# A change to a kernel

A Trainium2 kernel in raw Bass. Each change is traced through the code before it is run; then its result is given, and at the end why.

## The inputs

From the reference program:

~~~python
kernel_name = 'mk_xattn_ffn_d1_seqx_r8_7d802f'
~~~

The reference program's inputs, by name, type and shape:

~~~text
x: float32 [8, 56, 128]
ctx_768: float32 [8, 1500, 96]
L0_xattn_Wq: float32 [128, 512]
L0_xattn_Wk: float32 [96, 512]
L0_xattn_Wv: float32 [96, 512]
L0_xattn_Wout: float32 [512, 128]
L0_xattn_bout: float32 [128]
L0_ffn_clip_x: float32 [1]
L0_ffn_clip_down: float32 [1]
L0_ffn_w_gate: float32 [352, 128]
L0_ffn_w_up: float32 [352, 128]
L0_ffn_w_down: float32 [128, 352]
~~~

## The kernel

This version passes the check below. Parts that the changes do not touch are left out, as marked.

~~~python
import concourse.bass as bass
from concourse import mybir
from contextlib import ExitStack
F32 = mybir.dt.float32
F32R = mybir.dt.float32r
BF16 = mybir.dt.bfloat16
ACT = mybir.ActivationFunctionType
ALU = mybir.AluOpType
AX = mybir.AxisListType
B, S, D = 8, 56, 128
M, C = 1500, 96
H, DH = 8, 64
F = 352
KT = 125
T = M // KT
HQ = H * S
G = 4
GQ = HQ // G
MC = 500
NM = M // MC
CHUNKS = G * NM
PAIRS = B // 2
TOK = 2 * S
ALLTOK = B * S
LAG = 3
CTX_STEPS = (4, 6, 7, 9)
CHUNK_PLAN = (0, 2, 1, 2, 1, 2, 1, 2, 1)
FIRST_CHUNK_PLAN = (0, 0, 2, 2, 1, 2, 2, 1, 2)
DVE_HEADS = 2
RING = 4
SCALE = DH ** -0.5
EPS = 1e-5
QMAX = 127.0
ROUND = 1.5 * 2.0 ** 23
FT = [(0, 128), (128, 128), (256, 96)]
def program(nc, x_d, ctxT_d, ctx_d, wqT_d, wkT_d, wvT_d, wout_d, bout_d, clipx_d, clipd_d,
            wg_d, wu_d, wd_d, out_d):
    stack = ExitStack()
    with stack:
        def sb(name, shape, dt=F32):
            return stack.enter_context(nc.sbuf_tensor(name, shape, dt))
        def ps(name, cols=512, dt=F32):
            return stack.enter_context(nc.psum_tensor(name, [128, cols], dt))
        def sem(name):
            return stack.enter_context(nc.semaphore(name))
        ident = sb("ident", [128, 128])
# ... lines 47 to 66 left out
        xh = sb("xh", [TOK, PAIRS, D])
# ... lines 68 to 92 left out
        wt2 = sb("wt2", [128, 6 * D + F], BF16)
        wgT, wuT = sb("wgT", [D, F], BF16), sb("wuT", [D, F], BF16)
        wdT = sb("wdT", [128, 3, D], BF16)
        wmax = sb("wmax", [128, 7])
        wscale, winv = sb("wscale", [128, 7]), sb("winv", [128, 7])
        xmax = sb("xmax", [TOK, PAIRS])
        xmax1 = sb("xmax1", [TOK, 1])
        xs = sb("xs", [128, 3])
        xscale = sb("xscale", [128, 6])
        xhT = sb("xhT", [D, ALLTOK])
        xt1, xt2 = sb("xt1", [D, ALLTOK]), sb("xt2", [D, ALLTOK], BF16)
        xq = sb("xq", [D, ALLTOK], BF16)
        silu = sb("silu", [128, 3, ALLTOK])
        hh = sb("hh", [128, 3, ALLTOK])
        hmax = sb("hmax", [128, 3])
        hmax1 = sb("hmax1", [128, 1])
        hs = sb("hs", [128, 3])
        ht1, ht2 = sb("ht1", [128, 3, ALLTOK]), sb("ht2", [128, 3, ALLTOK], BF16)
        hq = sb("hq", [128, 3, ALLTOK], BF16)
        x1T, y = sb("x1T", [D, ALLTOK]), sb("y", [D, ALLTOK])
        warm = sb("warm", [1, 2])
        filler = sb("filler", [128, 1], BF16)
        q_full = [buf[0:C, j, S:ALLTOK] for buf in (silu, hh, ht1) for j in range(3)]
        p_s = [ps(f"p_s{i}") for i in range(2)]
        p_m = ps("p_m", NM * 512)
        p_o = [ps(f"p_o{i}") for i in range(2)]
        p_x = ps("p_x")
        p_mb = [p_m[:, 512 * i:512 * i + 512] for i in range(NM)]
        q_banks = [p_s[0], p_s[1], p_o[0], p_o[1]]
        g_banks = [p_s[0], p_s[1], p_x]
        u_banks = p_mb
        names = """x_loaded qk_loaded vo_loaded bias_loaded ffn_loaded ident_made consts_made
            ln_step pow_made xn_made xnT_made xnT_copied wqk_made wqk_copied wvo_made wvo_copied
            q_made q_hi_made q_lo_made ones_made q_copied
            ctxT_hi_made ctxT_lo_made ctx_hi_made ctx_lo_made
            max_scored chunk_max_made max_made scored exp_made lo_made pv_done norm_step attn_made
            projected x1_made ln2_step veps2_made pow2_made xh_made
            w_step w_step2 warm_made first_q_made first_q_lo_made last_q_lo_made filler_made row_made w_quantised wT_made wT_copied clip_exp clip_step
            xhT_made xhT_copied xmax_step xmax3_step xscale_made xmax_spread x_quantised gate_made up_made silu_made h_step
            hmax_ready hmax_spread h_step2 q_full_made last_attn_made x1T_made x1T_copied h_quantised y_made y_step out_stored act_warm""".split()
        sems = {n: sem(n) for n in names}
        s = type("Sems", (), sems)
        ctxT_loaded = [sem(f"ctxT_loaded{p}") for p in range(2)]
        ctx_loaded = [sem(f"ctx_loaded{p}") for p in range(2)]
        max_moved = [sem(f"max_moved{p}") for p in range(2)]
        block = stack.enter_context(nc.Block())
        def batches(eng, batch):
            batch(0, 0, 0, True, False)
            with eng.Fori(1, PAIRS) as i:
                batch(2 * i - 1, 1, i - 1, False, False)
                batch(2 * i, 0, i, False, False)
            batch(B - 1, 1, PAIRS - 1, False, True)
        @block.sync
        def _(sp):
            def load_ctx(b, par, half):
                sp.dma_start(ctxT_in[par][:, :], ctxT_d[bass.ds(b, 1), :, :].rearrange("o c m -> (o c) m"))\
                    .then_inc(ctxT_loaded[par], 16)
                sp.dma_start(ctx_in[par][:, :, :].rearrange("k t c -> k (t c)"),
                             ctx_d[bass.ds(b, 1), :, :].rearrange("o k n -> (o k) n"))\
                    .then_inc(ctx_loaded[par], 16)
            def move_max(b, par):
                for g in range(G):
                    sp.wait_ge(s.max_made, G * b + g + 1)
                    sp.dma_start(q_now[par][C:C + 1, g * GQ:(g + 1) * GQ].bitcast(F32),
                                 maxima[par][:, g:g + 1]).then_inc(max_moved[par], 16)
            sp.dma_start(x_in[:, :, :], x_d).then_inc(s.x_loaded, 16)
            sp.dma_start(wqT[:, :, :], wqT_d).then_inc(s.qk_loaded, 16)
            load_ctx(0, 0, 0)
            sp.wait_ge(s.qk_loaded, 32)
            load_ctx(1, 1, 0)
            sp.dma_start(wg[:, 0:2, :], wg_d[0:256, :].rearrange("(t p) h -> p t h", p=128)).then_inc(s.ffn_loaded, 16)
            sp.dma_start(wg[0:96, 2, :], wg_d[256:F, :]).then_inc(s.ffn_loaded, 16)
            sp.dma_start(wu[:, 0:2, :], wu_d[0:256, :].rearrange("(t p) h -> p t h", p=128)).then_inc(s.ffn_loaded, 16)
            sp.dma_start(wu[0:96, 2, :], wu_d[256:F, :]).then_inc(s.ffn_loaded, 16)
            sp.dma_start(wd[:, :], wd_d).then_inc(s.ffn_loaded, 16)
            def load_second_next(b, par, half):
                sp.wait_ge(s.ctxT_lo_made, b + 1)
                sp.wait_ge(s.ctx_lo_made, b + 1)
                load_ctx(b + 2, par, half)
            load_second_next(0, 0, 0)
            move_max(1, 1)
            with sp.Fori(1, PAIRS - 1) as i:
                load_second_next(2 * i - 1, 1, i)
                move_max(2 * i, 0)
                load_second_next(2 * i, 0, i)
                move_max(2 * i + 1, 1)
            load_second_next(B - 3, 1, 0)
            move_max(B - 2, 0)
            move_max(B - 1, 1)
            sp.wait_ge(s.y_step, 2)
            sp.dma_start(out_d, y[:, :]).then_inc(s.out_stored, 16)
            sp.wait_ge(s.out_stored, 16)
        @block.gpsimd
        def _(pool):
            pool.memset(ident[:, :], 0.0).then_inc(s.ident_made, 1)
            pool.wait_ge(s.ident_made, 1)
            pool.memset(minus_half[:, :], -0.5).then_inc(s.consts_made, 1)
            pool.wait_ge(s.consts_made, 1)
            pool.affine_select(out=ident[:, :], in_=ident[:, :], compare_op=ALU.not_equal, fill=1.0,
                               base=0, pattern=[[-1, 128]], channel_multiplier=1).then_inc(s.ident_made, 1)
            pool.wait_ge(s.ident_made, 2)
            pool.tensor_copy(ident16[:, :], ident[:, :]).then_inc(s.ident_made, 1)
            pool.wait_ge(s.ident_made, 3)
            def ones(p):
                pool.memset(ctxT_hi[p][C:C + 1, :].bitcast(F32), -1.0).then_inc(s.ones_made, 1)
                pool.wait_ge(s.ones_made, 2 * p + 1)
                pool.memset(ctx_hi[p][:, :, C:D].bitcast(F32), 1.0).then_inc(s.ones_made, 1)
                pool.wait_ge(s.ones_made, 2 * p + 2)
            ones(0)
            pool.wait_ge(s.ln_step, 3)
            pool.tensor_tensor(rstd[:, :], veps[:, :], minus_half[:, :], ALU.pow).then_inc(s.pow_made, 1)
            pool.wait_ge(s.pow_made, 1)
            ones(1)
            pool.wait_ge(s.ctxT_hi_made, 1)
            pool.tensor_tensor(ctxT_lo[0][:, :], ctxT_in[0][:, :], ctxT_hi[0][0:C, :], ALU.subtract)\
                .then_inc(s.ctxT_lo_made, 1)
            for h in range(H - DVE_HEADS):
                pool.wait_ge(s.q_full_made, h + 1)
                pool.tensor_tensor(q_lo[:, 1:B, h * S:(h + 1) * S],
                                   q_full[h].rearrange("p (b i) -> p b i", i=S),
                                   q_hi[:, 1:B, h * S:(h + 1) * S], ALU.subtract).then_inc(s.q_lo_made, 1)
            def batch(b, par, half, first, last):
                for t in range(T):
                    n = T * b + t
                    k = t % RING
                    pool.wait_ge(s.exp_made, 2 * n + 2)
                    pool.tensor_tensor(e_lo[:, k, :], e_full[:, k, :], e_hi[:, k, :], ALU.subtract)\
                        .then_inc(s.lo_made, 1)
                    if not first and not last and par == 0 and t == 8:
                        pool.wait_ge(s.veps2_made, half)
                        pool.tensor_tensor(rstd2[:, :], veps2[:, :], minus_half[:, 0:1], ALU.pow)\
                            .then_inc(s.pow2_made, 1)
            batches(pool, batch)
            pool.wait_ge(s.veps2_made, PAIRS)
            pool.tensor_tensor(rstd2[:, :], veps2[:, :], minus_half[:, 0:1], ALU.pow).then_inc(s.pow2_made, 1)
        @block.scalar
        def _(act):
# ... lines 230 to 242 left out
            act.wait_ge(s.xnT_made, 1)
            act.activation(xnT[:, 0:TOK], p_mb[2][:, 0:TOK], ACT.Copy).then_inc(s.xnT_copied, 1)
            for g in range(G):
                act.wait_ge(s.first_q_made, g + 1)
                act.activation(q_now[0][0:C, g * GQ:(g + 1) * GQ], q_banks[g][0:C, 0:GQ], ACT.Copy)\
                    .then_inc(s.q_copied, 1)
            act.wait_ge(s.xnT_made, 2)
            act.activation(xnT[:, TOK:ALLTOK], p_x[:, TOK:ALLTOK], ACT.Copy).then_inc(s.xnT_copied, 1)
            act.wait_ge(s.bias_loaded, 48)
            act.activation(sig127[:, :], clips[:, :], ACT.Exp, scale=-1.0).then_inc(s.clip_exp, 1)
            def row_copy(k, cols):
                act.wait_ge(s.row_made, k + 1)
                act.activation(q_now[0][C:C + 1, cols], p_x[C:C + 1, cols], ACT.Copy)\
                    .then_inc(max_moved[0], 8 * G)
            for h in range(H):
# ... lines 258 to 264 left out
                if h < H - DVE_HEADS:
                    act.activation(q_full[h], q_psum, ACT.Copy).then_inc(s.q_full_made, 1)
            act.wait_ge(s.q_hi_made, H)
            def copy_q(b, par):
                act.activation(q_now[par][0:C, :], q_hi[:, bass.ds(b, 1), :].rearrange("c o n -> c (o n)"),
                               ACT.Copy).then_inc(s.q_copied, 1)
            def split_ctx_hi(b, par, half, part):
                if part == 0:
                    act.wait_ge(ctx_loaded[par], 16 * half + 16)
                tiles = slice(part * 3, part * 3 + 3)
                act.activation(ctx_hi[par][:, tiles, 0:C], ctx_in[par][:, tiles, :], ACT.Copy)\
                    .then_inc(s.ctx_hi_made, 1)
            def batch(b, par, half, first, last):
                if not last and not first:
                    copy_q(b + 1, 1 - par)
                for t in range(T):
                    n = T * b + t
                    k = t % RING
                    if first and t == 1:
                        copy_q(b + 1, 1 - par)
                    if first and t in (2, 6):
                        part = t // 4
                        act.wait_ge(s.wvo_made, part + 1)
                        act.activation(wvo[:, 4 * part:4 * part + 4, :],
                                       p_x[0:C, 0:4 * D].rearrange("p (h c) -> p h c", c=D), ACT.Copy)\
                            .then_inc(s.wvo_copied, 1)
                    if not last and t in CTX_STEPS:
                        split_ctx_hi(b + 1, 1 - par, half + par, CTX_STEPS.index(t))
                    act.wait_ge(s.scored, n + 1)
                    if not (first and t < RING):
                        act.wait_ge(s.pv_done, n - RING + 1)
                    act.activation(e_hi[:, k, :], p_s[t % 2][0:KT, 0:HQ], ACT.Exp, scale=SCALE)\
                        .then_inc(s.exp_made, 1)
                    act.activation(e_full[:, k, :], p_s[t % 2][0:KT, 0:HQ], ACT.Exp, scale=SCALE)\
                        .then_inc(s.exp_made, 1)
            batches(act, batch)
            act.activation(warm[:, :], sig127[0:1, :], ACT.Silu).then_inc(s.act_warm, 1)
            act.wait_ge(s.xhT_made, 1)
            act.activation(xhT[:, :], p_s[1][:, 0:ALLTOK], ACT.Copy).then_inc(s.xhT_copied, 1)
            act.wait_ge(s.x1T_made, 1)
            act.activation(x1T[:, :], p_s[0][:, 0:ALLTOK], ACT.Copy).then_inc(s.x1T_copied, 1)
            act.wait_ge(s.xscale_made, 1)
            for f, (f0, fn) in enumerate(FT):
                act.wait_ge(s.gate_made, f + 1)
                act.activation(silu[0:fn, f, :], g_banks[f][0:fn, 0:ALLTOK], ACT.Silu,
                               scale=xscale[0:fn, f:f + 1]).then_inc(s.silu_made, 1)
        @block.vector
        def _(dve):
            dve.memset(filler[:, :], 0.0).then_inc(s.filler_made, 1)
            dve.memset(warm[:, :], 0.0).then_inc(s.warm_made, 1)
            dve.memset(hmax[:, :], 0.0)
            dve.memset(wmax[:, :], 1.0).then_inc(s.w_step, 1)
            dve.wait_ge(s.x_loaded, 16)
            for p in range(PAIRS):
                last = dve.bn_stats(stats[:, p, :], x_in[:, p, :])
            last.then_inc(s.ln_step, 1)
            dve.wait_ge(s.ln_step, 1)
            for p in range(PAIRS):
                last = dve.bn_aggr(mv[:, p, :], stats[:, p, :])
            last.then_inc(s.ln_step, 1)
            dve.wait_ge(s.ln_step, 2)
            dve.tensor_scalar(veps[:, :], mv[:, :, 1], EPS, None, ALU.add).then_inc(s.ln_step, 1)
            dve.wait_ge(s.ln_step, 3)
            dve.wait_ge(s.pow_made, 1)
            newton(dve, rstd[:, :], nt[:, :], veps[:, :], s.ln_step, 3)
            def split_ctxT_hi(b, par, half, first=False):
                dve.wait_ge(ctxT_loaded[par], 16 * half + 16)
                if not first:
                    dve.wait_ge(s.scored, T * (b - 1))
                dve.tensor_copy(ctxT_hi[par][0:C, :], ctxT_in[par][:, :]).then_inc(s.ctxT_hi_made, 1)
            for p in range(PAIRS):
                if p == 1:
                    split_ctxT_hi(0, 0, 0, True)
                dve.tensor_scalar(xn[:, p, :], x_in[:, p, :], mv[:, p, 0:1], rstd[:, p:p + 1],
                                  ALU.subtract, ALU.mult).then_inc(s.xn_made, 1)
            def split_ctxT_lo(b, par):
                dve.wait_ge(s.ctxT_hi_made, b + 1)
                dve.tensor_tensor(ctxT_lo[par][:, :], ctxT_in[par][:, :], ctxT_hi[par][0:C, :], ALU.subtract)\
                    .then_inc(s.ctxT_lo_made, 1)
            def split_ctx_lo(b, par):
                dve.wait_ge(s.ctx_hi_made, 4 * (b + 1))
                dve.tensor_tensor(ctx_lo[par][:, :, :], ctx_in[par][:, :, :], ctx_hi[par][:, :, 0:C],
                                  ALU.subtract).then_inc(s.ctx_lo_made, 1)
            def chunk(b, c):
                dve.wait_ge(s.max_scored, CHUNKS * b + c + 1)
                dve.reduce_max(chunk_max[:, c // NM, c % NM:c % NM + 1], p_mb[c % NM][0:GQ, 0:MC], AX.X)\
                    .then_inc(s.chunk_max_made, 1)
            def group(b, par, g):
                dve.wait_ge(s.chunk_max_made, CHUNKS * b + NM * g + NM)
                dve.reduce_max(maxima[par][:, g:g + 1], chunk_max[:, g, :], AX.X).then_inc(s.max_made, 1)
            def first_q_lo(g):
                dve.wait_ge(s.q_copied, g + 1)
                cols = slice(g * GQ, (g + 1) * GQ)
                dve.tensor_tensor(q_lo[:, 0, cols], q_banks[g][0:C, 0:GQ], q_now[0][0:C, cols], ALU.subtract)\
                    .then_inc(s.first_q_lo_made, 1)
# ... lines 360 to 371 left out
            for h in range(H - DVE_HEADS, H):
                dve.wait_ge(s.q_hi_made, h + 1)
                heads_q = slice(h * S, (h + 1) * S)
                dve.tensor_tensor(q_lo[:, 1:B, heads_q],
                                  q_banks[h % 4][0:C, S:ALLTOK].rearrange("p (b i) -> p b i", i=S),
                                  q_hi[:, 1:B, heads_q], ALU.subtract).then_inc(s.last_q_lo_made, 1)
            def normalise(b, par, step):
                done = 5 * b
                if step == 0:
                    dve.wait_ge(s.pv_done, T * b + T)
                    dve.transpose(den_t[:, :], p_o[par][C:128, 0:HQ]).then_inc(s.norm_step, 1)
                elif step == 1:
                    dve.wait_ge(s.norm_step, done + 1)
                    dve.reciprocal(inv_t[0:32, :], den_t[:, :].rearrange("p (k j) -> p k j", j=32)[:, :, 0])\
                        .then_inc(s.norm_step, 1)
                elif step == 2:
                    dve.wait_ge(s.norm_step, done + 2)
                    dve.tensor_copy(inv_t[32:64, :], inv_t[0:32, :]).then_inc(s.norm_step, 1)
                    dve.tensor_copy(inv_t[64:96, :], inv_t[0:32, :]).then_inc(s.norm_step, 1)
                elif step == 3:
                    dve.wait_ge(s.norm_step, done + 4)
                    dve.transpose(inv[:, :], inv_t[:, :].unsqueeze(2).to_broadcast([C, HQ // 32, 32]))\
                        .then_inc(s.norm_step, 1)
                else:
                    dve.wait_ge(s.norm_step, done + 5)
                    dve.tensor_tensor(attn[:, :, par, :], p_o[par][0:C, 0:HQ].rearrange("p (h i) -> p h i", i=S),
                                      inv[:, :].rearrange("p (h i) -> p h i", i=S), ALU.mult)\
                        .then_inc(s.attn_made, 1)
# ... lines 400 to 413 left out
            def residual(p, step):
# ... lines 415 to 427 left out
                else:
                    dve.wait_ge(s.ln2_step, 6 * p + 2)
                    dve.tensor_scalar(veps2[:, :], mv2[:, 1:2], EPS, None, ALU.add).then_inc(s.veps2_made, 1)
            def layernorm2(p):
                dve.wait_ge(s.pow2_made, p + 1)
                newton(dve, rstd2[:, :], nt2[:, :], veps2[:, :], s.ln2_step, 6 * p + 2)
                dve.tensor_scalar(xh[:, bass.ds(p, 1), :].rearrange("t o n -> t (o n)"), x1_now[:, :],
                                  mv2[:, 0:1], rstd2[:, :], ALU.subtract, ALU.mult).then_inc(s.xh_made, 1)
            def quantise_weights():
                dve.wait_ge(s.ffn_loaded, 80)
                for k, w in ((0, wg), (3, wu)):
                    dve.reduce_max(wmax[:, k:k + 2], w[:, 0:2, :], AX.X, apply_absolute_value=True)
                    dve.reduce_max(wmax[0:96, k + 2:k + 3], w[0:96, 2, :], AX.X, apply_absolute_value=True)
                dve.reduce_max(wmax[:, 6:7], wd[:, :], AX.X, apply_absolute_value=True).then_inc(s.w_step, 1)
                dve.wait_ge(s.w_step, 2)
                dve.tensor_scalar(wscale[:, :], wmax[:, :], 1.0 / QMAX, None, ALU.mult).then_inc(s.w_step, 1)
                dve.wait_ge(s.w_step, 3)
                dve.reciprocal(winv[:, :], wscale[:, :]).then_inc(s.w_step, 1)
                dve.wait_ge(s.w_step, 4)
                jobs = [(w[0:fn, f, :], q[0:fn, f, :], winv[0:fn, k + f:k + f + 1], slice((k + f) * D, (k + f + 1) * D))
                        for k, w, q in ((0, wg, wg_q), (3, wu, wu_q)) for f, (_, fn) in enumerate(FT)]
                jobs += [(wd[:, :], wd_q[:, :], winv[:, 6:7], slice(6 * D, 6 * D + F))]
                for w, q, r, cols in jobs:
                    dve.tensor_scalar(wt1[0:w.shape[0], cols], w, r, ROUND, ALU.mult, ALU.add).then_inc(s.w_step, 1)
                for n, (w, q, r, cols) in enumerate(jobs):
                    fn = w.shape[0]
                    dve.wait_ge(s.w_step, 5 + n)
                    dve.tensor_scalar(wt2[0:fn, cols], wt1[0:fn, cols], ROUND, QMAX, ALU.subtract, ALU.min)\
                        .then_inc(s.w_step2, 1)
                for n, (w, q, r, cols) in enumerate(jobs):
                    dve.wait_ge(s.w_step2, 1 + n)
                    dve.tensor_scalar(q, wt2[0:w.shape[0], cols], -QMAX - 1, None, ALU.max)\
                        .then_inc(s.w_quantised, 1)
            def copy_weights():
                src = p_x[:, :].bitcast(BF16)
                for k, dst in enumerate((wgT[:, :], wuT[:, :], wdT[:, :, :])):
                    dve.wait_ge(s.wT_made, k + 1)
                    if k < 2:
                        dve.tensor_copy(dst, src[:, 0:F]).then_inc(s.wT_copied, 1)
                    else:
                        dve.tensor_copy(dst[:, 0:2, :], src[:, 0:2 * D].rearrange("p (f n) -> p f n", n=D))
                        dve.tensor_copy(dst[0:96, 2, :], src[0:96, 2 * D:3 * D]).then_inc(s.wT_copied, 1)
            def batch(b, par, half, first, last):
                nxt, nhalf = b + 1, half + par
                if not last and not first:
                    split_ctxT_hi(nxt, 1 - par, nhalf)
                split_ctx_lo(b, par)
                if first:
                    dve.wait_ge(s.bias_loaded, 48)
                    dve.tensor_tensor(xb[:, :, :], x_in[:, :, :],
                                      bout[:, :].unsqueeze(1).to_broadcast([TOK, PAIRS, D]), ALU.add)
                    dve.wait_ge(s.clip_exp, 1)
                    dve.tensor_scalar(sig127[:, :], sig127[:, :], 1.0, QMAX, ALU.add, ALU.mult)\
                        .then_inc(s.clip_step, 1)
                    dve.wait_ge(s.clip_step, 1)
                    dve.reciprocal(sig127[:, :], sig127[:, :]).then_inc(s.attn_made, 1)
                if last:
                    for step in range(5):
                        normalise(b - 1, 1 - par, step)
                    quantise_weights()
                    copy_weights()
                    return
                for c in range(CHUNKS):
                    chunk(nxt, c)
                    if not first and 2 <= c <= 6:
                        normalise(b - 1, 1 - par, c - 2)
                    if not first and par == 0 and 8 <= c:
                        residual(half - 1, c - 8)
                    if c >= NM and c % NM == 0:
                        group(nxt, 1 - par, c // NM - 1)
                group(nxt, 1 - par, G - 1)
                split_ctxT_lo(nxt, 1 - par)
                if not first and par == 0:
                    layernorm2(half - 1)
            batches(dve, batch)
            dve.reduce_max(xmax[:, 0:3], xh[:, 0:3, :], AX.X, apply_absolute_value=True).then_inc(s.xmax3_step, 1)
            dve.wait_ge(s.xmax3_step, 1)
            dve.reduce_max(xmax[:, 2:3], xmax[:, 0:3], AX.X).then_inc(s.xmax_step, 1)
            normalise_last()
            for step in range(4):
                residual(PAIRS - 1, step)
            dve.wait_ge(s.ln2_step, 6 * PAIRS - 4)
            dve.tensor_scalar(x1_now[:, :], x1_now[:, :], mv2[:, 0:1], None, ALU.subtract).then_inc(s.xmax_step, 1)
            dve.wait_ge(s.xmax_step, 2)
            dve.reduce_max(xmax1[:, :], x1_now[:, :], AX.X, apply_absolute_value=True).then_inc(s.xmax_step, 1)
            dve.wait_ge(s.pow2_made, PAIRS)
            newton(dve, rstd2[:, :], nt2[:, :], veps2[:, :], s.ln2_step, 6 * (PAIRS - 1) + 2)
            dve.tensor_tensor(xmax[:, 3:4], xmax1[:, :], rstd2[:, :], ALU.mult).then_inc(s.xmax_step, 1)
            dve.tensor_scalar(xh[:, PAIRS - 1, :], x1_now[:, :], rstd2[:, :], None, ALU.mult).then_inc(s.xh_made, 1)
            dve.wait_ge(s.xmax_spread, 1)
            dve.reduce_max(xs[:, 0:1], p_mb[0][:, 0:2 * TOK], AX.X).then_inc(s.xmax_step, 1)
            dve.wait_ge(s.xmax_step, 5)
            dve.tensor_scalar(xs[:, 1:2], xs[:, 0:1], sig127[:, 0:1], None, ALU.mult).then_inc(s.xmax_step, 1)
            dve.wait_ge(s.xmax_step, 6)
            dve.reciprocal(xs[:, 2:3], xs[:, 1:2]).then_inc(s.xmax_step, 1)
            dve.tensor_scalar(xscale[:, :], wscale[:, 0:6], xs[:, 1:2], None, ALU.mult).then_inc(s.xscale_made, 1)
            dve.wait_ge(s.xmax_step, 7)
            dve.wait_ge(s.xhT_copied, 1)
            dve.tensor_scalar(xt1[:, :], xhT[:, :], xs[:, 2:3], ROUND, ALU.mult, ALU.add).then_inc(s.xmax_step, 1)
            dve.wait_ge(s.xmax_step, 8)
            dve.tensor_scalar(xt2[:, :], xt1[:, :], ROUND, QMAX, ALU.subtract, ALU.min).then_inc(s.xmax_step, 1)
            dve.wait_ge(s.xmax_step, 9)
            dve.tensor_scalar(xq[:, :], xt2[:, :], -QMAX - 1, None, ALU.max).then_inc(s.x_quantised, 1)
            for f, (_, fn) in enumerate(FT):
                dve.wait_ge(s.up_made, f + 1)
                dve.wait_ge(s.silu_made, f + 1)
                dve.scalar_tensor_tensor(hh[0:fn, f, :], u_banks[f][0:fn, 0:ALLTOK], xscale[0:fn, 3 + f:4 + f],
                                         silu[0:fn, f, :], ALU.mult, ALU.mult).then_inc(s.h_step, 1)
                dve.wait_ge(s.h_step, f + 1)
                last = dve.reduce_max(hmax[0:fn, f:f + 1], hh[0:fn, f, :], AX.X, apply_absolute_value=True)
            last.then_inc(s.h_step, 1)
            dve.wait_ge(s.h_step, 4)
            dve.reduce_max(hmax1[:, :], hmax[:, :], AX.X).then_inc(s.hmax_ready, 1)
            dve.wait_ge(s.hmax_spread, 1)
            dve.reduce_max(hs[:, 0:1], p_o[0][:, 0:128], AX.X).then_inc(s.h_step, 1)
            dve.wait_ge(s.h_step, 5)
            dve.tensor_scalar(hs[:, 1:2], hs[:, 0:1], sig127[:, 1:2], None, ALU.mult).then_inc(s.h_step, 1)
            dve.wait_ge(s.h_step, 6)
            dve.reciprocal(hs[:, 2:3], hs[:, 1:2]).then_inc(s.h_step, 1)
            dve.wait_ge(s.h_step, 7)
            for k, (fn, tiles) in enumerate(((128, slice(0, 2)), (96, slice(2, 3)))):
                dve.tensor_scalar(ht1[0:fn, tiles, :], hh[0:fn, tiles, :], hs[0:fn, 2:3], ROUND, ALU.mult, ALU.add)\
                    .then_inc(s.h_step, 1)
            dve.tensor_tensor(hs[:, 0:1], hs[:, 1:2], wscale[:, 6:7], ALU.mult).then_inc(s.y_step, 1)
            for k, (fn, tiles) in enumerate(((128, slice(0, 2)), (96, slice(2, 3)))):
                dve.wait_ge(s.h_step, 8 + k)
                dve.tensor_scalar(ht2[0:fn, tiles, :], ht1[0:fn, tiles, :], ROUND, QMAX, ALU.subtract, ALU.min)\
                    .then_inc(s.h_step2, 1)
            for k, (fn, tiles) in enumerate(((128, slice(0, 2)), (96, slice(2, 3)))):
                dve.wait_ge(s.h_step2, 1 + k)
                dve.tensor_scalar(hq[0:fn, tiles, :], ht2[0:fn, tiles, :], -QMAX - 1, None, ALU.max)\
                    .then_inc(s.h_quantised, 1)
            dve.wait_ge(s.y_made, 1)
            dve.wait_ge(s.x1T_copied, 1)
            dve.scalar_tensor_tensor(y[:, :], p_o[1][:, 0:ALLTOK], hs[:, 0:1], x1T[:, :], ALU.mult, ALU.add)\
                .then_inc(s.y_step, 1)
        @block.tensor
        def _(pe):
            def busy(n, bank):
                for _ in range(n):
                    pe.matmul(bank[:, :], filler[:, 0:1].to_broadcast([128, 128]), filler[:, 0:1].to_broadcast([128, 512]), start=True, stop=True)
            pe.wait_ge(s.filler_made, 1)
            busy(11, p_x)
            pe.wait_ge(s.qk_loaded, 32)
            for h in range(H):
# ... lines 573 to 577 left out
            pe.wait_ge(s.xn_made, 1)
            pe.transpose(p_mb[2][:, 0:TOK], xn[:, 0, :], ident[0:TOK, 0:TOK]).then_inc(s.xnT_made, 1)
            def max_chunk(b, par, c, first=False):
                g, k = c // NM, c % NM
                if c == 0:
                    pe.wait_ge(s.ctxT_hi_made, b + 1)
                if first or c == 0:
                    pe.wait_ge(s.q_copied, g + 1 if first else b + G)
                if not (first and c < NM):
                    pe.wait_ge(s.chunk_max_made, CHUNKS * b + c - NM + 1)
                pe.matmul(p_mb[k][0:GQ, 0:MC], q_now[par][0:C, g * GQ:(g + 1) * GQ],
                          ctxT_hi[par][0:C, k * MC:(k + 1) * MC], start=True, stop=True).then_inc(s.max_scored, 1)
            def scores(b, par, half, t, first):
                n = T * b + t
# ... lines 592 to 604 left out
                if first and t == 0:
                    pe.wait_ge(max_moved[0], 16 * G)
                pe.matmul(o, ctxT_hi[par][:, keys], q_now[par][:, :], start=False, stop=True).then_inc(s.scored, 1)
            def weighted(b, par, t, early=False):
                n = T * b + t
                k = t % RING
                if t == 0:
                    pe.wait_ge(s.ctx_lo_made, b + 1)
                    if early:
                        pe.wait_ge(s.last_q_lo_made, DVE_HEADS)
                    else:
                        pe.wait_ge(s.attn_made, b)
                pe.wait_ge(s.exp_made, 2 * n + 1)
                pe.matmul(p_o[par][:, 0:HQ], ctx_hi[par][:, t, :], e_hi[:, k, :], start=(t == 0), stop=False,
                          skip_group_check=True)
                pe.matmul(p_o[par][0:C, 0:HQ], ctx_lo[par][:, t, :], e_hi[:, k, :], start=False, stop=False,
                          skip_group_check=True)
                pe.wait_ge(s.lo_made, n + 1)
                pe.matmul(p_o[par][:, 0:HQ], ctx_hi[par][:, t, :], e_lo[:, k, :], start=False, stop=(t == T - 1),
                          skip_group_check=True).then_inc(s.pv_done, 1)
            def project(p, static=False):
                pe.wait_ge(s.attn_made, 2 * p + 3)
                for h in range(H):
                    last = pe.matmul(p_x[0:TOK, 0:D], attn[:, h, :, :].rearrange("c b i -> c (b i)"), wvo[:, h, :],
                                     start=(h == 0), stop=(h == H - 1))
                last.then_inc(s.projected, 1)
            def project_last(p):
                for h in range(H):
                    pe.wait_ge(s.last_attn_made, 1 + h // 4)
                    last = pe.matmul(p_x[0:TOK, 0:D], attn[:, h, :, :].rearrange("c b i -> c (b i)"), wvo[:, h, :],
                                     start=(h == 0), stop=(h == H - 1))
                last.then_inc(s.projected, 1)
            def weights_vo(k):
                if k == 0:
                    pe.wait_ge(s.vo_loaded, 32)
                else:
                    pe.wait_ge(s.wvo_copied, k)
                for j in range(4):
                    last = pe.matmul(p_x[0:C, j * D:(j + 1) * D], wvT[:, 4 * k + j, :], wout[:, 4 * k + j, :],
                                     start=True, stop=True)
                last.then_inc(s.wvo_made, 1)
            def transpose_weights(k):
                if k == 0:
                    pe.wait_ge(s.w_quantised, 7)
                else:
                    pe.wait_ge(s.wT_copied, k)
                o = p_x[:, :].bitcast(BF16)
                for f, (f0, fn) in enumerate(FT):
                    if k < 2:
                        last = pe.transpose(o[:, f0:f0 + fn], (wg_q, wu_q)[k][0:fn, f, :], ident16[0:fn, 0:fn])
                    else:
                        last = pe.transpose(o[0:fn, f * D:(f + 1) * D], wd_q[:, f0:f0 + fn], ident16[:, :])
                last.then_inc(s.wT_made, 1)
            def query(h):
                if h < 4:
                    pe.wait_ge(s.first_q_lo_made, h + 1)
                else:
                    pe.wait_ge(s.q_full_made, h - 3)
                pe.matmul(q_banks[h % 4][0:C, S:ALLTOK], wqk[:, h, :], xnT[:, S:ALLTOK], start=True, stop=True)\
                    .then_inc(s.q_made, 1)
            def row(g):
                return pe.matmul(p_x[C:C + 1, g * GQ:(g + 1) * GQ], maxima[0][:, g:g + 1], ident[0:GQ, 0:GQ],
                                 start=True, stop=True)
# ... lines 668 to 695 left out
            def batch(b, par, half, first, last):
                for t in range(T):
                    scores(b, par, half, t, first)
                    plan = FIRST_CHUNK_PLAN if first else CHUNK_PLAN
                    if not last:
                        for c in range(sum(plan[:t]), sum(plan[:t + 1])):
                            max_chunk(b + 1, 1 - par, c)
                    if not first and par == 0 and t == 6:
                        project(half - 1)
                    if first and t in (1, 5):
                        weights_vo(t // 4)
                    if last and t in (9, 10, 11):
                        transpose_weights(t - 9)
                    if t >= LAG:
                        weighted(b, par, t - LAG, early=first)
                    elif not first:
                        weighted(b - 1, 1 - par, T - LAG + t)
            batch(0, 0, 0, True, False)
            pe.wait_ge(s.q_lo_made, H - DVE_HEADS)
            pe.wait_ge(s.ones_made, 4)
            with pe.Fori(1, PAIRS) as i:
                batch(2 * i - 1, 1, i - 1, False, False)
                batch(2 * i, 0, i, False, False)
            batch(B - 1, 1, PAIRS - 1, False, True)
            for t in range(T - LAG, T):
                weighted(B - 1, 1, t)
            pe.wait_ge(s.xh_made, PAIRS - 1)
            for p in range(PAIRS - 1):
                pe.transpose(p_s[1][:, p * TOK:(p + 1) * TOK], xh[:, p, :], ident[0:TOK, 0:TOK])
                pe.transpose(p_s[0][:, p * TOK:(p + 1) * TOK], x1[:, p, :], ident[0:TOK, 0:TOK])
            pe.wait_ge(s.xmax_step, 1)
            pe.matmul(p_mb[0][:, 0:TOK], xmax[:, 2:3].to_broadcast([TOK, 128]), ident[0:TOK, 0:TOK],
                      start=True, stop=True)
            project_last(PAIRS - 1)
            pe.wait_ge(s.xmax_step, 4)
            pe.matmul(p_mb[0][:, TOK:2 * TOK], xmax[:, 3:4].to_broadcast([TOK, 128]), ident[0:TOK, 0:TOK],
                      start=True, stop=True).then_inc(s.xmax_spread, 1)
            pe.wait_ge(s.xh_made, PAIRS)
            pe.transpose(p_s[1][:, (PAIRS - 1) * TOK:PAIRS * TOK], xh[:, PAIRS - 1, :], ident[0:TOK, 0:TOK])\
                .then_inc(s.xhT_made, 1)
            pe.transpose(p_s[0][:, (PAIRS - 1) * TOK:PAIRS * TOK], x1[:, PAIRS - 1, :], ident[0:TOK, 0:TOK])\
                .then_inc(s.x1T_made, 1)
            pe.wait_ge(s.x1T_copied, 1)
            pe.wait_ge(s.x_quantised, 1)
            for f, (f0, fn) in enumerate(FT):
                pe.matmul(g_banks[f][0:fn, 0:ALLTOK], wgT[:, f0:f0 + fn], xq[:, :], start=True, stop=True)\
                    .then_inc(s.gate_made, 1)
                pe.matmul(u_banks[f][0:fn, 0:ALLTOK], wuT[:, f0:f0 + fn], xq[:, :], start=True, stop=True)\
                    .then_inc(s.up_made, 1)
            pe.wait_ge(s.hmax_ready, 1)
            pe.matmul(p_o[0][:, 0:128], hmax1[:, 0:1].to_broadcast([128, 128]), ident[:, :],
                      start=True, stop=True).then_inc(s.hmax_spread, 1)
            pe.wait_ge(s.h_quantised, 2)
            for f, (f0, fn) in enumerate(FT):
                last = pe.matmul(p_o[1][:, 0:ALLTOK], wdT[0:fn, f, :], hq[0:fn, f, :], start=(f == 0), stop=(f == 2))
            last.then_inc(s.y_made, 1)
def newton(dve, r, t, v, step, n):
    dve.tensor_tensor(t, r, r, ALU.mult).then_inc(step, 1)
    dve.wait_ge(step, n + 1)
    dve.tensor_tensor(t, t, v, ALU.mult).then_inc(step, 1)
    dve.wait_ge(step, n + 2)
    dve.tensor_scalar(t, t, -0.5, 1.5, ALU.mult, ALU.add).then_inc(step, 1)
    dve.wait_ge(step, n + 3)
    dve.tensor_tensor(r, r, t, ALU.mult).then_inc(step, 1)
    dve.wait_ge(step, n + 4)
def kernel(x, ctx_768, L0_xattn_Wq, L0_xattn_Wk, L0_xattn_Wv, L0_xattn_Wout, L0_xattn_bout,
# ... lines 762 to 782 left out
    args = [nc.dram_tensor(k, v.shape, mybir.dt.from_np(v.dtype), kind="ExternalInput").ap() for k, v in arrays.items()]
    out = nc.dram_tensor("out_d", (D, ALLTOK), F32, kind="ExternalOutput").ap()
# ... lines 785 to 789 left out
~~~

## The check

Each version is built for the chip and then run in the instruction-level simulator with its race detector on. The run must end, and the outputs must be finite and agree with the reference within bounds. A version can fail by a data race, a semaphore race, a deadlock, NaN or inf, wrong values, a read of memory that it has not written, or a refusal by the build. The simulator fills memory that was never written with NaN and refuses most reads of bytes that still belong to an earlier tile.

## Change 1, to the kernel above

~~~diff
--- before.py
+++ after.py
@@ -32,6 +32,7 @@
 EPS = 1e-5
 QMAX = 127.0
 ROUND = 1.5 * 2.0 ** 23
+HALVES = [slice(0, ALLTOK // 2), slice(ALLTOK // 2, ALLTOK)]
 FT = [(0, 128), (128, 128), (256, 96)]
 def program(nc, x_d, ctxT_d, ctx_d, wqT_d, wkT_d, wvT_d, wout_d, bout_d, clipx_d, clipd_d,
             wg_d, wu_d, wd_d, out_d):
@@ -99,7 +100,7 @@
         xmax1 = sb("xmax1", [TOK, 1])
         xs = sb("xs", [128, 3])
         xscale = sb("xscale", [128, 6])
-        xhT = sb("xhT", [D, ALLTOK])
+        rounding = sb("rounding", [128, 2])
         xt1, xt2 = sb("xt1", [D, ALLTOK]), sb("xt2", [D, ALLTOK], BF16)
         xq = sb("xq", [D, ALLTOK], BF16)
         silu = sb("silu", [128, 3, ALLTOK])
@@ -121,6 +122,8 @@
         q_banks = [p_s[0], p_s[1], p_o[0], p_o[1]]
         g_banks = [p_s[0], p_s[1], p_x]
         u_banks = p_mb
+        xh_banks = [p_o[0], p_s[1]]
+        y_banks = [p_o[0], p_o[1]]
         names = """x_loaded qk_loaded vo_loaded bias_loaded ffn_loaded ident_made consts_made
             ln_step pow_made xn_made xnT_made xnT_copied wqk_made wqk_copied wvo_made wvo_copied
             q_made q_hi_made q_lo_made ones_made q_copied
@@ -128,7 +131,7 @@
             max_scored chunk_max_made max_made scored exp_made lo_made pv_done norm_step attn_made
             projected x1_made ln2_step veps2_made pow2_made xh_made
             w_step w_step2 warm_made first_q_made first_q_lo_made last_q_lo_made filler_made row_made w_quantised wT_made wT_copied clip_exp clip_step
-            xhT_made xhT_copied xmax_step xmax3_step xscale_made xmax_spread x_quantised gate_made up_made silu_made h_step
+            xhT_made xhT_copied xmax_step xmax3_step xscale_made xmax_spread x_quantised x_raised h_raised h_made hs_made gate_made up_made silu_made h_step
             hmax_ready hmax_spread h_step2 q_full_made last_attn_made x1T_made x1T_copied h_quantised y_made y_step out_stored act_warm""".split()
         sems = {n: sem(n) for n in names}
         s = type("Sems", (), sems)
@@ -180,8 +183,8 @@
             move_max(B - 2, 0)
             move_max(B - 1, 1)
             sp.wait_ge(s.y_step, 2)
-            sp.dma_start(out_d, y[:, :]).then_inc(s.out_stored, 16)
-            sp.wait_ge(s.out_stored, 16)
+            sp.dma_start(out_d[:, HALVES[0]], y[:, HALVES[0]]).then_inc(s.out_stored, 16)
+            sp.wait_ge(s.out_stored, 32)
         @block.gpsimd
         def _(pool):
             pool.memset(ident[:, :], 0.0).then_inc(s.ident_made, 1)
@@ -298,21 +301,41 @@
                     act.activation(e_full[:, k, :], p_s[t % 2][0:KT, 0:HQ], ACT.Exp, scale=SCALE)\
                         .then_inc(s.exp_made, 1)
             batches(act, batch)
+            for k, dst in enumerate((wgT[:, :], wuT[:, :], wdT[:, :, :])):
+                src = p_mb[k].bitcast(BF16)
+                act.wait_ge(s.wT_made, k + 1)
+                if k < 2:
+                    act.activation(dst, src[:, 0:F], ACT.Copy).then_inc(s.wT_copied, 1)
+                else:
+                    act.activation(dst[:, 0:2, :], src[:, 0:2 * D].rearrange("p (f n) -> p f n", n=D), ACT.Copy)
+                    act.activation(dst[0:96, 2, :], src[0:96, 2 * D:3 * D], ACT.Copy).then_inc(s.wT_copied, 1)
             act.activation(warm[:, :], sig127[0:1, :], ACT.Silu).then_inc(s.act_warm, 1)
-            act.wait_ge(s.xhT_made, 1)
-            act.activation(xhT[:, :], p_s[1][:, 0:ALLTOK], ACT.Copy).then_inc(s.xhT_copied, 1)
             act.wait_ge(s.x1T_made, 1)
             act.activation(x1T[:, :], p_s[0][:, 0:ALLTOK], ACT.Copy).then_inc(s.x1T_copied, 1)
+            def raised(t1, t2, src, scale, count):
+                act.activation(t1, src, ACT.Identity, bias=rounding[0:src.shape[0], 0:1], scale=scale).then_inc(count, 1)
+                act.wait_ge(count, 1)
+                act.activation(t2, t1, ACT.Relu, bias=rounding[0:src.shape[0], 1:2]).then_inc(count, 1)
+            act.wait_ge(s.xmax_step, 7)
+            others = HALVES[1]
+            raised(xt1[:, others], xt2[:, others], xh_banks[1][:, others], xs[:, 2:3], s.x_raised)
             act.wait_ge(s.xscale_made, 1)
             for f, (f0, fn) in enumerate(FT):
                 act.wait_ge(s.gate_made, f + 1)
                 act.activation(silu[0:fn, f, :], g_banks[f][0:fn, 0:ALLTOK], ACT.Silu,
                                scale=xscale[0:fn, f:f + 1]).then_inc(s.silu_made, 1)
+            act.wait_ge(s.h_made, 2)
+            act.wait_ge(s.hs_made, 1)
+            raised(ht1[:, 1, :], ht2[:, 1, :], hh[:, 1, :], hs[:, 2:3], s.h_raised)
+            act.wait_ge(s.y_step, 3)
+            act.dma_start(out_d[:, HALVES[1]], y[:, HALVES[1]]).then_inc(s.out_stored, 16)
         @block.vector
         def _(dve):
             dve.memset(filler[:, :], 0.0).then_inc(s.filler_made, 1)
             dve.memset(warm[:, :], 0.0).then_inc(s.warm_made, 1)
             dve.memset(hmax[:, :], 0.0)
+            dve.memset(rounding[:, 0:1], ROUND)
+            dve.memset(rounding[:, 1:2], QMAX + 1 - ROUND)
             dve.memset(wmax[:, :], 1.0).then_inc(s.w_step, 1)
             dve.wait_ge(s.x_loaded, 16)
             for p in range(PAIRS):
@@ -458,15 +481,6 @@
                     dve.wait_ge(s.w_step2, 1 + n)
                     dve.tensor_scalar(q, wt2[0:w.shape[0], cols], -QMAX - 1, None, ALU.max)\
                         .then_inc(s.w_quantised, 1)
-            def copy_weights():
-                src = p_x[:, :].bitcast(BF16)
-                for k, dst in enumerate((wgT[:, :], wuT[:, :], wdT[:, :, :])):
-                    dve.wait_ge(s.wT_made, k + 1)
-                    if k < 2:
-                        dve.tensor_copy(dst, src[:, 0:F]).then_inc(s.wT_copied, 1)
-                    else:
-                        dve.tensor_copy(dst[:, 0:2, :], src[:, 0:2 * D].rearrange("p (f n) -> p f n", n=D))
-                        dve.tensor_copy(dst[0:96, 2, :], src[0:96, 2 * D:3 * D]).then_inc(s.wT_copied, 1)
             def batch(b, par, half, first, last):
                 nxt, nhalf = b + 1, half + par
                 if not last and not first:
@@ -485,7 +499,6 @@
                     for step in range(5):
                         normalise(b - 1, 1 - par, step)
                     quantise_weights()
-                    copy_weights()
                     return
                 for c in range(CHUNKS):
                     chunk(nxt, c)
@@ -521,46 +534,61 @@
             dve.wait_ge(s.xmax_step, 6)
             dve.reciprocal(xs[:, 2:3], xs[:, 1:2]).then_inc(s.xmax_step, 1)
             dve.tensor_scalar(xscale[:, :], wscale[:, 0:6], xs[:, 1:2], None, ALU.mult).then_inc(s.xscale_made, 1)
+            own, others = HALVES
             dve.wait_ge(s.xmax_step, 7)
-            dve.wait_ge(s.xhT_copied, 1)
-            dve.tensor_scalar(xt1[:, :], xhT[:, :], xs[:, 2:3], ROUND, ALU.mult, ALU.add).then_inc(s.xmax_step, 1)
+            dve.wait_ge(s.xhT_made, 1)
+            dve.tensor_scalar(xt1[:, own], xh_banks[0][:, own], xs[:, 2:3], ROUND, ALU.mult, ALU.add).then_inc(s.xmax_step, 1)
             dve.wait_ge(s.xmax_step, 8)
-            dve.tensor_scalar(xt2[:, :], xt1[:, :], ROUND, QMAX, ALU.subtract, ALU.min).then_inc(s.xmax_step, 1)
+            dve.tensor_scalar(xt2[:, own], xt1[:, own], ROUND, QMAX, ALU.subtract, ALU.min).then_inc(s.xmax_step, 1)
             dve.wait_ge(s.xmax_step, 9)
-            dve.tensor_scalar(xq[:, :], xt2[:, :], -QMAX - 1, None, ALU.max).then_inc(s.x_quantised, 1)
-            for f, (_, fn) in enumerate(FT):
+            dve.tensor_scalar(xq[:, own], xt2[:, own], -QMAX - 1, None, ALU.max)
+            dve.wait_ge(s.x_raised, 2)
+            dve.tensor_scalar(xq[:, others], xt2[:, others], QMAX + 1, QMAX, ALU.subtract, ALU.min).then_inc(s.x_quantised, 1)
+            def multiply(f):
+                fn = FT[f][1]
                 dve.wait_ge(s.up_made, f + 1)
                 dve.wait_ge(s.silu_made, f + 1)
                 dve.scalar_tensor_tensor(hh[0:fn, f, :], u_banks[f][0:fn, 0:ALLTOK], xscale[0:fn, 3 + f:4 + f],
-                                         silu[0:fn, f, :], ALU.mult, ALU.mult).then_inc(s.h_step, 1)
-                dve.wait_ge(s.h_step, f + 1)
-                last = dve.reduce_max(hmax[0:fn, f:f + 1], hh[0:fn, f, :], AX.X, apply_absolute_value=True)
-            last.then_inc(s.h_step, 1)
-            dve.wait_ge(s.h_step, 4)
+                                         silu[0:fn, f, :], ALU.mult, ALU.mult).then_inc(s.h_made, 1)
+            def largest(f):
+                fn = FT[f][1]
+                dve.wait_ge(s.h_made, f + 1)
+                return dve.reduce_max(hmax[0:fn, f:f + 1], hh[0:fn, f, :], AX.X, apply_absolute_value=True)
+            multiply(0)
+            multiply(1)
+            largest(0)
+            multiply(2)
+            largest(1)
+            largest(2).then_inc(s.h_step, 1)
+            dve.wait_ge(s.h_step, 1)
             dve.reduce_max(hmax1[:, :], hmax[:, :], AX.X).then_inc(s.hmax_ready, 1)
             dve.wait_ge(s.hmax_spread, 1)
             dve.reduce_max(hs[:, 0:1], p_o[0][:, 0:128], AX.X).then_inc(s.h_step, 1)
-            dve.wait_ge(s.h_step, 5)
+            dve.wait_ge(s.h_step, 2)
             dve.tensor_scalar(hs[:, 1:2], hs[:, 0:1], sig127[:, 1:2], None, ALU.mult).then_inc(s.h_step, 1)
-            dve.wait_ge(s.h_step, 6)
-            dve.reciprocal(hs[:, 2:3], hs[:, 1:2]).then_inc(s.h_step, 1)
-            dve.wait_ge(s.h_step, 7)
-            for k, (fn, tiles) in enumerate(((128, slice(0, 2)), (96, slice(2, 3)))):
-                dve.tensor_scalar(ht1[0:fn, tiles, :], hh[0:fn, tiles, :], hs[0:fn, 2:3], ROUND, ALU.mult, ALU.add)\
+            dve.wait_ge(s.h_step, 3)
+            dve.reciprocal(hs[:, 2:3], hs[:, 1:2]).then_inc(s.hs_made, 1)
+            dve.wait_ge(s.hs_made, 1)
+            for k, f in enumerate((0, 2)):
+                fn = FT[f][1]
+                dve.tensor_scalar(ht1[0:fn, f, :], hh[0:fn, f, :], hs[0:fn, 2:3], ROUND, ALU.mult, ALU.add)\
                     .then_inc(s.h_step, 1)
             dve.tensor_tensor(hs[:, 0:1], hs[:, 1:2], wscale[:, 6:7], ALU.mult).then_inc(s.y_step, 1)
-            for k, (fn, tiles) in enumerate(((128, slice(0, 2)), (96, slice(2, 3)))):
-                dve.wait_ge(s.h_step, 8 + k)
-                dve.tensor_scalar(ht2[0:fn, tiles, :], ht1[0:fn, tiles, :], ROUND, QMAX, ALU.subtract, ALU.min)\
+            for k, f in enumerate((0, 2)):
+                fn = FT[f][1]
+                dve.wait_ge(s.h_step, 4 + k)
+                dve.tensor_scalar(ht2[0:fn, f, :], ht1[0:fn, f, :], ROUND, QMAX, ALU.subtract, ALU.min)\
                     .then_inc(s.h_step2, 1)
-            for k, (fn, tiles) in enumerate(((128, slice(0, 2)), (96, slice(2, 3)))):
-                dve.wait_ge(s.h_step2, 1 + k)
-                dve.tensor_scalar(hq[0:fn, tiles, :], ht2[0:fn, tiles, :], -QMAX - 1, None, ALU.max)\
-                    .then_inc(s.h_quantised, 1)
-            dve.wait_ge(s.y_made, 1)
-            dve.wait_ge(s.x1T_copied, 1)
-            dve.scalar_tensor_tensor(y[:, :], p_o[1][:, 0:ALLTOK], hs[:, 0:1], x1T[:, :], ALU.mult, ALU.add)\
-                .then_inc(s.y_step, 1)
+            dve.wait_ge(s.h_step2, 1)
+            dve.tensor_scalar(hq[:, 0, :], ht2[:, 0, :], -QMAX - 1, None, ALU.max).then_inc(s.h_quantised, 1)
+            dve.wait_ge(s.h_raised, 2)
+            dve.tensor_scalar(hq[:, 1, :], ht2[:, 1, :], QMAX + 1, QMAX, ALU.subtract, ALU.min).then_inc(s.h_quantised, 1)
+            dve.wait_ge(s.h_step2, 2)
+            dve.tensor_scalar(hq[0:96, 2, :], ht2[0:96, 2, :], -QMAX - 1, None, ALU.max).then_inc(s.h_quantised, 1)
+            for k, cols in enumerate(HALVES):
+                dve.wait_ge(s.y_made, k + 1)
+                dve.scalar_tensor_tensor(y[:, cols], y_banks[k][:, 0:ALLTOK // 2], hs[:, 0:1], x1T[:, cols],
+                                         ALU.mult, ALU.add).then_inc(s.y_step, 1)
         @block.tensor
         def _(pe):
             def busy(n, bank):
@@ -644,11 +672,7 @@
                                      start=True, stop=True)
                 last.then_inc(s.wvo_made, 1)
             def transpose_weights(k):
-                if k == 0:
-                    pe.wait_ge(s.w_quantised, 7)
-                else:
-                    pe.wait_ge(s.wT_copied, k)
-                o = p_x[:, :].bitcast(BF16)
+                o = p_mb[k].bitcast(BF16)
                 for f, (f0, fn) in enumerate(FT):
                     if k < 2:
                         last = pe.transpose(o[:, f0:f0 + fn], (wg_q, wu_q)[k][0:fn, f, :], ident16[0:fn, 0:fn])
@@ -704,8 +728,6 @@
                         project(half - 1)
                     if first and t in (1, 5):
                         weights_vo(t // 4)
-                    if last and t in (9, 10, 11):
-                        transpose_weights(t - 9)
                     if t >= LAG:
                         weighted(b, par, t - LAG, early=first)
                     elif not first:
@@ -717,24 +739,30 @@
                 batch(2 * i - 1, 1, i - 1, False, False)
                 batch(2 * i, 0, i, False, False)
             batch(B - 1, 1, PAIRS - 1, False, True)
+            pe.wait_ge(s.w_quantised, 7)
             for t in range(T - LAG, T):
+                transpose_weights(t - (T - LAG))
                 weighted(B - 1, 1, t)
             pe.wait_ge(s.xh_made, PAIRS - 1)
             for p in range(PAIRS - 1):
-                pe.transpose(p_s[1][:, p * TOK:(p + 1) * TOK], xh[:, p, :], ident[0:TOK, 0:TOK])
+                pe.transpose(xh_banks[p // 2][:, p * TOK:(p + 1) * TOK], xh[:, p, :], ident[0:TOK, 0:TOK])
                 pe.transpose(p_s[0][:, p * TOK:(p + 1) * TOK], x1[:, p, :], ident[0:TOK, 0:TOK])
+            pe.wait_ge(s.wT_copied, 3)
             pe.wait_ge(s.xmax_step, 1)
             pe.matmul(p_mb[0][:, 0:TOK], xmax[:, 2:3].to_broadcast([TOK, 128]), ident[0:TOK, 0:TOK],
                       start=True, stop=True)
+            busy(4, p_mb[1])
             project_last(PAIRS - 1)
+            busy(12, p_mb[1])
             pe.wait_ge(s.xmax_step, 4)
             pe.matmul(p_mb[0][:, TOK:2 * TOK], xmax[:, 3:4].to_broadcast([TOK, 128]), ident[0:TOK, 0:TOK],
                       start=True, stop=True).then_inc(s.xmax_spread, 1)
             pe.wait_ge(s.xh_made, PAIRS)
-            pe.transpose(p_s[1][:, (PAIRS - 1) * TOK:PAIRS * TOK], xh[:, PAIRS - 1, :], ident[0:TOK, 0:TOK])\
+            pe.transpose(xh_banks[1][:, (PAIRS - 1) * TOK:PAIRS * TOK], xh[:, PAIRS - 1, :], ident[0:TOK, 0:TOK])\
                 .then_inc(s.xhT_made, 1)
             pe.transpose(p_s[0][:, (PAIRS - 1) * TOK:PAIRS * TOK], x1[:, PAIRS - 1, :], ident[0:TOK, 0:TOK])\
                 .then_inc(s.x1T_made, 1)
+            busy(6, p_mb[1])
             pe.wait_ge(s.x1T_copied, 1)
             pe.wait_ge(s.x_quantised, 1)
             for f, (f0, fn) in enumerate(FT):
@@ -742,13 +770,18 @@
                     .then_inc(s.gate_made, 1)
                 pe.matmul(u_banks[f][0:fn, 0:ALLTOK], wuT[:, f0:f0 + fn], xq[:, :], start=True, stop=True)\
                     .then_inc(s.up_made, 1)
+            busy(12, p_o[1])
             pe.wait_ge(s.hmax_ready, 1)
             pe.matmul(p_o[0][:, 0:128], hmax1[:, 0:1].to_broadcast([128, 128]), ident[:, :],
                       start=True, stop=True).then_inc(s.hmax_spread, 1)
-            pe.wait_ge(s.h_quantised, 2)
+            busy(8, p_o[1])
             for f, (f0, fn) in enumerate(FT):
-                last = pe.matmul(p_o[1][:, 0:ALLTOK], wdT[0:fn, f, :], hq[0:fn, f, :], start=(f == 0), stop=(f == 2))
-            last.then_inc(s.y_made, 1)
+                pe.wait_ge(s.h_quantised, f + 1)
+                for k, cols in enumerate(HALVES):
+                    last = pe.matmul(y_banks[k][:, 0:ALLTOK // 2], wdT[0:fn, f, :], hq[0:fn, f, cols],
+                                     start=(f == 0), stop=(f == 2))
+                    if f == 2:
+                        last.then_inc(s.y_made, 1)
 def newton(dve, r, t, v, step, n):
     dve.tensor_tensor(t, r, r, ALU.mult).then_inc(step, 1)
     dve.wait_ge(step, n + 1)
~~~

### Trace

1. Hunks in order.
- `HALVES` = 0:224 and 224:448.
- `xhT` goes; `rounding` [128,2] is new.
- `xh_banks` = p_o[0], p_s[1]; `y_banks` = p_o[0], p_o[1].
- New semaphores `x_raised`, `h_raised`, `h_made`, `hs_made`.
- SP stores half 0 and waits for `out_stored` 32.
- ACT: weight copies from `p_mb[k]`, `raised` on x half 1 and h tile 1, the DMA of half 1; the xhT copy goes.
- DVE: two `rounding` memsets; `copy_weights` and its call go; x and h quantisation split; y in halves.
- PE: `transpose_weights` writes `p_mb[k]` after the last batch; xh transposes go to `xh_banks`; `busy` on p_mb[1] and p_o[1]; down matmuls in halves.

2. Weight transposes. `pe.wait_ge(s.w_quantised, 7)` now stands before t = 9, 10, 11, giving k = 0, 1, 2, one bank each. Earlier readers of p_mb include the DVE `chunk` reduces, those of batch 7 last, and ACT's first `xnT` copy. `w_quantised` comes from later DVE instructions that follow `split_ctx_lo` and `normalise` waits. The group reduces wait `chunk_max_made` up to 96, so all chunk reads are complete. The removed `wT_copied` wait guarded reuse of p_x, which no longer happens. Each view is bf16; writes span 0:352 or 0:288 with even runs. ACT waits `wT_made` k+1 and reads [128,352], [128,256→0:2*D=256] and [96, 256:384]. With D = 128, wd tiles occupy 0:128, 128:256, 256:384, the last on 96 partitions, as read. This corrects the 288 above to 384.

3. Cycle check on those waits. ACT's last exp needs `pv_done` n−3 = 92 for n = 95. PE gives 93 by the end of batch 7 (weighted t = 8), before the `w_quantised` wait. `weighted(7,1,t)` needs only exp and `lo_made`, never `wT_copied`. `pe.wait_ge(s.wT_copied, 3)` precedes the p_mb[0] matmul and `busy(4, p_mb[1])`, so the ACT reads of those banks are done. No cycle.

4. xh transposes into p_o[0] (p = 0, 1, columns 0:224). p_o[0] held batch 6 output, read by `normalise(6, 0, step)` on DVE. Step 4 increments `attn_made` and `quantise_weights` follows. Is the read complete? `w_quantised` 7 comes from DVE instructions separated from step 4 by several self-waits on `w_step`, whose increments come from later instructions of a strict-FIFO queue. The Trainium skill, "PSUM — Partial Sum Buffer", gives VectorE queues as strict FIFO and says increments on an engine instruction fire at completion. It warns that guards go by bank. The PE wait on `w_quantised` covers the whole bank.

5. p_s[1] (p = 2 at 224:336, p = 3 at 336:448) follows `weighted(7,1,11)`, which waited `exp_made` and `lo_made` 96. `lo_made` 96 follows `exp_made` 192, so the ACT reads are done. The DVE reads p_o[0][:, 0:224] after `dve.wait_ge(s.xhT_made, 1)`, incremented by a later PE transpose; matmuls complete in order.

6. ACT reads `xh_banks[1][:, others]` = p_s[1][:, 224:448]. The removed block held `act.wait_ge(s.xhT_made, 1)`. Does another wait cover it? `act.wait_ge(s.x1T_made, 1)` remains, and that increment sits on the PE transpose issued after the last xh transpose. The Trainium skill, "TensorE: Matmul & The Clock Gate", states that matmuls start and end in program order, which closes it. `xmax_step` 7 covers `xs[:, 2:3]`: increments run 1, 2, 3, 4, then reduce 5, scale 6, reciprocal 7. The DVE's 8 comes later and cannot stand in for 7, since it follows the DVE's own wait on 7.

7. `rounding` is written by DVE memsets without an increment. The next instruction, the `wmax` memset, and later DVE increments reach ACT through `xmax_step` 7. The bias is an fp32 SBUF [128,1] pointer, as is the scale.

8. Numbers in `raised`. t1 = fma(x, inv, ROUND) rounds to ROUND + r in fp32. The second bias is 128 − 12582912 = −12582784, exact. Relu gives max(r+128, 0). Then the DVE computes min(t2 − 128, 127) = clamp(r, −128, 127). t2 is bf16: integers up to 256 are exact, and larger ones round but stay at or above 256, so they clamp to 127. The fused rounding may flip a rare tie, a one-step difference. Identity and Relu are in every table set.

9. `x_raised`: 1 after Identity, self-wait, 2 after Relu; the DVE waits 2. `xq[:, own]` has no increment but precedes the instruction that increments `x_quantised` on the same queue. The halves of xt1 and xt2 are disjoint between engines, and the PSUM banks differ (DVE p_o[0], ACT p_s[1]). Gate f = 1 overwrites p_s[1] after `x_quantised`, which follows `x_raised` 2. `busy(6, p_mb[1])` precedes the up matmul in PE order.

10. h chain. `h_made` runs 1, 2, 3 from multiply 0, 1, 2; `largest(f)` waits f+1. `h_step`: 1 at `largest(2)`, 2 reduce, 3 scale, 4 and 5 for ht1 tiles 0 and 2, matching waits `4 + k`. ACT waits `h_made` 2 and `hs_made` 1 before reading hh[:, 1, :] and hs[:, 2:3]. The DVE later writes only hs[:, 0:1]. `ht1[:, 1, :]` aliases `q_full` index 7, but only h < 6 are used. `h_quantised` runs tile 0, 1, 2 in DVE order, matching `f + 1`.

11. `busy(12, p_o[1])` and `busy(8, p_o[1])`. p_o[1] held batch 7 output; its reader `normalise_last` is left out. The printed DVE code places it before `x_quantised`, which PE waited on. The hmax matmul into p_o[0] follows `hmax_ready`, after the DVE's xt1 read of that bank. Down matmul f = 0 into p_o[0] waits `h_quantised` 1, which follows `h_step` 2, the reduce over p_o[0][:, 0:128]. Each half is its own bank with `start=(f == 0)`, overwriting filler in 0:224, so the groups do not clear each other.

12. y. `y_made` is 1 for half 0 and 2 for half 1. The DVE reads p_o[0] while PE writes p_o[1], a different bank. The removed `dve.wait_ge(s.x1T_copied, 1)` is covered: PE waits `x1T_copied` before the gates, and `y_made` follows. `hs[:, 0:1]` is written by the instruction with `y_step` 1; the reader has no wait on it, as before. Between them the DVE waits `h_step2`, incremented by later instructions of that queue, so the write has completed.

13. Stores. `y_step` 2 is half 0, 3 is half 1. SP and ACT write disjoint DRAM columns in 896-byte runs. Both add 16 to `out_stored`, and the only wait is for the full 32. The Trainium skill, "DMA: Bandwidth & Descriptors", warns against partial counts on a shared semaphore; none is waited on here. It does not say whether two queues may share one semaphore under the race detector.

14. Weighing. No certain fault was found. The riskiest new access is ACT's read of p_s[1] without `xhT_made`, closed by `act.wait_ge(s.x1T_made, 1)`. Remaining risks are the shared `out_stored` across two queues and orders carried by queue completion. The forecast is a pass.

Verdict before the run: it passes the check (chance of passing: 72 in 100).

### Result

The version passed the check.

## Why change 1 passed

A near version failed with a data race:

~~~text
PsumBankConflict: PSUM bank conflict (core 0): DVE READ(p_s1) and the earlier Activation READ(p_s1) both use PSUM bank 1, partitions 0-31, and nothing orders them: the earlier instruction is Activation instruction #268 and engine DVE is only synchronized with Activation instructions through #265.
Prior Instruction I-825 : ACT Activation wait:S[xmax_step]>=7 out=[dt.float32@xt1_set+224:[[448, 128], [1, 224]]] in=[dt.float32@p_s1_set+224:[[512, 128], [1, 224]], dt.float32@rounding_set:[[2, 128], [1, 1]], dt.float32@xs_set+2:[[3, 128], [1, 1]], 0] func=ActivationFunctionType.Identity  update:S[x_raised]++1
[cut]
~~~

From that version to this one:

~~~diff
--- before.py
+++ after.py
@@ -123,4 +123,5 @@
         g_banks = [p_s[0], p_s[1], p_x]
         u_banks = p_mb
+        xh_banks = [p_o[0], p_s[1]]
         y_banks = [p_o[0], p_o[1]]
         names = """x_loaded qk_loaded vo_loaded bias_loaded ffn_loaded ident_made consts_made
@@ -318,5 +319,5 @@
             act.wait_ge(s.xmax_step, 7)
             others = HALVES[1]
-            raised(xt1[:, others], xt2[:, others], p_s[1][:, others], xs[:, 2:3], s.x_raised)
+            raised(xt1[:, others], xt2[:, others], xh_banks[1][:, others], xs[:, 2:3], s.x_raised)
             act.wait_ge(s.xscale_made, 1)
             for f, (f0, fn) in enumerate(FT):
@@ -537,5 +538,5 @@
             dve.wait_ge(s.xmax_step, 7)
             dve.wait_ge(s.xhT_made, 1)
-            dve.tensor_scalar(xt1[:, own], p_s[1][:, own], xs[:, 2:3], ROUND, ALU.mult, ALU.add).then_inc(s.xmax_step, 1)
+            dve.tensor_scalar(xt1[:, own], xh_banks[0][:, own], xs[:, 2:3], ROUND, ALU.mult, ALU.add).then_inc(s.xmax_step, 1)
             dve.wait_ge(s.xmax_step, 8)
             dve.tensor_scalar(xt2[:, own], xt1[:, own], ROUND, QMAX, ALU.subtract, ALU.min).then_inc(s.xmax_step, 1)
@@ -745,5 +746,5 @@
             pe.wait_ge(s.xh_made, PAIRS - 1)
             for p in range(PAIRS - 1):
-                pe.transpose(p_s[1][:, p * TOK:(p + 1) * TOK], xh[:, p, :], ident[0:TOK, 0:TOK])
+                pe.transpose(xh_banks[p // 2][:, p * TOK:(p + 1) * TOK], xh[:, p, :], ident[0:TOK, 0:TOK])
                 pe.transpose(p_s[0][:, p * TOK:(p + 1) * TOK], x1[:, p, :], ident[0:TOK, 0:TOK])
             pe.wait_ge(s.wT_copied, 3)
@@ -758,5 +759,5 @@
                       start=True, stop=True).then_inc(s.xmax_spread, 1)
             pe.wait_ge(s.xh_made, PAIRS)
-            pe.transpose(p_s[1][:, (PAIRS - 1) * TOK:PAIRS * TOK], xh[:, PAIRS - 1, :], ident[0:TOK, 0:TOK])\
+            pe.transpose(xh_banks[1][:, (PAIRS - 1) * TOK:PAIRS * TOK], xh[:, PAIRS - 1, :], ident[0:TOK, 0:TOK])\
                 .then_inc(s.xhT_made, 1)
             pe.transpose(p_s[0][:, (PAIRS - 1) * TOK:PAIRS * TOK], x1[:, PAIRS - 1, :], ident[0:TOK, 0:TOK])\
~~~

The easiest place to break is the split quantisation of the transposed `xh`. After `xmax_step` reaches 7, DVE and ACT both read PSUM with no wait on each other: DVE columns 0:224, ACT columns 224:448. It holds through `xh_banks = [p_o[0], p_s[1]]`. `xh_banks[p // 2]` sends pairs 0 and 1 to `p_o[0]` and pair 2 to `p_s[1]`, where pair 3 also lands. DVE reads `xh_banks[0][:, own]` and ACT reads `xh_banks[1][:, others]`, so each engine has its own bank.

In the near version both engines read `p_s[1]`. The message names ACT's Identity, I-825, reading `p_s1_set+224`. The DVE instruction is cut off; it is likely `tensor_scalar(xt1[:, own], p_s[1][:, own], ...)`, whose waits (`xmax_step` 7, `xhT_made` 1) are raised by DVE and PE, not ACT.

The rule: two engines must not use one PSUM bank and quadrant unordered, even two reads of disjoint columns. It comes from the message and from the Trainium skill, "PSUM — Partial Sum Buffer", which agree. The original kernel was protected because ACT alone read the transposed `xh` in `p_s[1]`, and DVE read the SBUF copy `xhT` after `xhT_copied`.

The new write into `p_o[0]` follows `pe.wait_ge(s.w_quantised, 7)`, raised after DVE's batch 6 `normalise` reads. On the chip: not run.

The trace in hindsight. Step 9 decided it: "the PSUM banks differ (DVE p_o[0], ACT p_s[1])", the split the near version lacked. Step 14 ranked ACT's lost `xhT_made` wait as riskiest instead; `x1T_made` does close that one.

Step 2 said wd writes span "0:288"; the true span is 0:384 (3 × 128), corrected within the step.

The pass settles, for the simulator only, `out_stored` shared by SP and ACT (step 13) and the orders carried by later DVE increments (steps 4, 7, 9, 12).

Step 11 rested on the left-out `normalise_last`. Step 2's list of earlier `p_mb` readers and step 10's "only h < 6" cover printed lines alone.

To carry over. When a change splits the reading of one PSUM result between VectorE and ScalarE by columns, check that the halves lie in different banks or that a semaphore orders the two reads. Disjoint columns of one bank and quadrant still collide, read against read included.
